# A change to a kernel

A Trainium2 kernel in raw Bass. Each change is traced through the code before it is run; then its result is given, and at the end why.

## The inputs

From the reference program:

~~~python
kernel_name = 'mk_vit_tower_cls_d1_tok_img1024_r4_9d7a92'
~~~

The reference program's inputs, by name, type and shape:

~~~text
x: float32 [64, 96, 96, 3]
cls_tok: float32 [1, 1, 256]
L0_tok_W_proj: float32 [256, 768]
L0_tok_b_proj: float32 [256]
L0_tok_pos_emb: float32 [36, 256]
L0_attn_W_qkv: float32 [256, 768]
L0_attn_b_qkv: float32 [768]
L0_attn_W_out: float32 [256, 256]
L0_attn_b_out: float32 [256]
L0_ffn_w1: float32 [1024, 256]
L0_ffn_conv_w: float32 [1024, 1, 3]
L0_ffn_conv_b: float32 [1024]
L0_ffn_w2: float32 [256, 1024]
~~~

## The kernel

This version passes the check below. Parts that the changes do not touch are left out, as marked.

~~~python
from contextlib import ExitStack
import numpy as np
import concourse.bass as bass
from concourse import mybir
F32 = mybir.dt.float32
BF16 = mybir.dt.bfloat16
ALU = mybir.AluOpType
ACT = mybir.ActivationFunctionType
AX = mybir.AxisListType
IMAGES, SIDE, CHANNELS = 64, 96, 3
PATCH = 16
GRID = SIDE // PATCH
TOKENS = GRID * GRID + 1
E = 256
HEADS = 16
DH = E // HEADS
HIDDEN = 1024
PATCH_DIM = PATCH * PATCH * CHANNELS
STRIP = PATCH * CHANNELS
LN_EPS = 1e-5
QUANT_EPS = 1e-5
QUANT_MAX = 127.0
ATTN_SCALE = E ** -0.5
ROUND = 12582912.0
P = 128
GI = 16
GROUPS = IMAGES // GI
GT = GI * TOKENS
HALF = GT // 2
HI = GI // 2
TILES = -(-GT // P)
ROWS = [min(P, GT - t * P) for t in range(TILES)]
BAND = GI * GRID
PC = PATCH_DIM // P
EC = E // P
HC = HIDDEN // P
PAIRS = GI // 2
SPAN = 64 + TOKENS
HH = HEADS // 2
TRI = 3
TK = TRI * TOKENS
NTRI = -(-HEADS // TRI)
DV = DH + 1
PITCH = TOKENS + 1
BANK = 512
XFILLS = 2 * PC
QFILLS = 8
C_ID, C_ONE = 0, P
C_SUM = 2 * P
C_ALL = C_SUM + HEADS
def triple_start(j):
    return min(TRI * j, HEADS - TRI)
def slot(h):
    return h - triple_start(h // TRI)
def constants():
    c = np.zeros((P, C_ALL), np.float32)
    c[:, C_ID:C_ID + P] = np.eye(P)
    c[:, C_ONE:C_ONE + P] = 1.0
    for h in range(HEADS):
        c[slot(h) * TOKENS:(slot(h) + 1) * TOKENS, C_SUM + h] = 1.0
    return c
PER_GROUP = dict(
    x_left=8 * GRID, x_right=8 * GRID, xt_filled=XFILLS, xt_evac=XFILLS, patch_filled=TILES, h0_added=TILES,
    stats1=TILES, mv1=TILES, var1=1, rstd1=1, xn1=TILES, h0b=TILES, xnt_filled=TILES, xnt_evac=TILES,
    qk_filled=QFILLS, qk_evac=QFILLS, kb=16 * HH, v_filled=TILES, v_ready=TILES, v_stored=32, vblk=16 * HEADS,
    s_filled=PAIRS, mx=PAIRS, sub=PAIRS, probs=PAIRS, pt_filled=PAIRS, pt_evac=PAIRS,
    av_filled=PAIRS, rec=PAIRS, o_ready=PAIRS, ot_filled=PAIRS, ot_evac=PAIRS,
    op_filled=TILES, h1=TILES, stats2=TILES, mv2=TILES, var2=1, rstd2=1, xn2=TILES, am2=TILES,
    clip1=1, inv1=1, sc1=1, q1s=TILES, q1=TILES, q1t_filled=TILES, q1t_evac=TILES, dg1=TILES, rb_filled=TILES,
    rbc=1, g_filled=HC, hs=HC, acc0=HC, acc1=HC, acc2=HC, u=HC, mag=HC, amax=HC, amt_filled=1, am3=2, clip2=1, inv2=1,
    sc2=1, dg2=TILES, sb_filled=TILES, us=HC, q2=HC, y_filled=HC, out_ready=TILES, out_stored=16 * TILES,
)
CREDIT = dict(out_ready=1, out_stored=1)
def build(nc, x, cls_tok, w_proj, b_proj, pos, w_qkv, b_qkv, w_out, b_out, w1, conv_w, conv_b, w2, consts, out):
    ctx = ExitStack()
    with ctx:
        def sb(name, shape, dt=F32):
            return ctx.enter_context(nc.sbuf_tensor(name, shape, dt))
        def sem(name):
            return ctx.enter_context(nc.semaphore(name))
# ... lines 81 to 84 left out
        wqkv = sb("wqkv", [P, EC, 3 * E])
# ... lines 86 to 94 left out
        wstat = sb("wstat", [P, 12])
# ... lines 96 to 99 left out
        mv1 = sb("mv1", [P, TILES, 2])
        small1 = sb("small1", [P, 3, TILES])
# ... lines 102 to 110 left out
        PTW = NTRI * SPAN
# ... lines 112 to 117 left out
        h1 = sb("h1", [P, TILES, E])
        st2 = sb("st2", [P, TILES, 6])
        mv2 = sb("mv2", [P, TILES, 2])
        small2 = sb("small2", [P, 7, TILES])
        xn2 = sb("xn2", [P, TILES, E])
        xn1 = xn2
        q1 = sb("q1", [P, 2, E], BF16)
        q1T = sb("q1T", [P, EC, GT], BF16)
        diag = sb("diag", [P, TILES, P])
        rbc = sb("rbc", [P, GT])
# ... lines 128 to 131 left out
        q2 = sb("q2", [P, HC, GT], BF16)
# ... lines 133 to 139 left out
        ps = ctx.enter_context(nc.psum_tensor("ps", [P, 8 * BANK], F32))
        def bank(b, n=1):
            return ps[:, b * BANK:(b + n) * BANK]
        held = sem("held")
        vscr = nc.dram_tensor("vscr", [GT, E], F32).ap()
        tscr = nc.dram_tensor("tscr", [GT, E], F32).ap()
        S = {name: sem(name) for name in PER_GROUP}
        def upto(name, g, n=None):
            k = PER_GROUP[name]
            return g * k + (k if n is None else n) + CREDIT.get(name, 0)
# ... lines 150 to 159 left out
        def pairs_of(t):
            return -(-(t * P + ROWS[t]) // (2 * TOKENS))
        def mid_order(with_front):
            order = []
            for s in range(PAIRS + 4):
                order += [("project", t) for t in range(TILES) if pairs_of(t) + 3 == s]
                order += [(k, s - d) for k, d in (("scores", 0), ("turn_probs", 1), ("values", 2), ("turn_out", 3))
                          if 0 <= s - d < PAIRS]
                if s == 0:
                    order += [("qk_late", 6), ("qk_late", 7)] + [("residual", t) for t in range(TILES)]
                if with_front and s >= PAIRS + 1:
                    f = 4 * (s - PAIRS - 1)
                    order += [("pixels", i) for i in range(f, f + 4)]
            return order
        def back_order(with_front):
            order = [("load_silu", 0), ("rstd2", 0)] + [("norm2", t) for t in range(TILES)] + [("scale1", 0)]
            order += [("diag1", t) for t in range(TILES)]
            order += [("patch", 0), ("patch", 1)]
            order += [("row_scale1", t) for t in range(TILES)]
            order += [("embed", 0), ("quant1", 0), ("quant1", 1), ("quant1", 2), ("quant1", 3),
                      ("rbc", 0), ("quant1", 4), ("embed", 1), ("expand", 0), ("patch", 2), ("expand", 1)]
            front = {0: [("patch", 3), ("embed", 2)], 1: [("patch", 4), ("embed", 3)],
                     2: [("embed", 4), ("rstd1", 0)],
                     3: [("norm1", t) for t in range(TILES)] + [("turn1", 0), ("turn1", 1)],
                     4: [("turn1", 2), ("turn1", 3), ("turn1", 4), ("qk", 0)],
                     5: [("qk", 1), ("qk", 2)], 6: [("qk", 3), ("vals", 0)],
                     7: [("vals", 1), ("vals", 2)], 8: [("vals", 3), ("vals", 4)]}
            for c in range(HC + 2):
                if 2 <= c + 1 < HC:
                    order.append(("expand", c + 1))
                if c < HC:
                    order.append(("hidden", c))
                if 0 <= c - 1 < HC:
                    order.append(("conv", c - 1))
                if 0 <= c - 2 < HC:
                    order.append(("absmax", c - 2))
                order += front.get(c, [])
            order += [("turn_max", 0), ("scale2", 0), ("qk", 4), ("qk", 5)]
            order += [("diag2", t) for t in range(TILES)] + [("row_scale2", t) for t in range(TILES)]
            order += [("quant2", c) for c in range(HC)] + [("down", c) for c in range(HC)]
            order += [("result", t) for t in range(TILES)]
            return order if with_front else [(k, i) for k, i in order if k not in FRONT_STEPS]
        FRONT_STEPS = {"pixels", "patch", "embed", "rstd1", "norm1", "turn1", "qk", "vals"}
        FRONT0 = [("pixels", i) for i in range(XFILLS)] + [("patch", 0), ("patch", 1), ("embed", 0), ("patch", 2),
                  ("embed", 1), ("patch", 3), ("embed", 2), ("w_sum", 0), ("patch", 4), ("embed", 3), ("w_sum", 1),
                  ("embed", 4), ("rstd1", 0), ("w_scale", 0)]\
            + [("norm1", t) for t in range(TILES)] + [("ternary", 0), ("ternary", 1)] + [("turn1", t) for t in range(TILES)]\
            + [("qk", i) for i in range(4)] + [("vals", t) for t in range(TILES)] + [("qk", 4), ("qk", 5)]\
            + [("turn_weights", 0)]
        def run(engine, steps):
            def play(order, g):
                for name, i in order:
                    if name in steps:
                        steps[name](g + 1 if name in FRONT_STEPS else g, i)
            play(FRONT0, -1)
            with engine.Fori(0, GROUPS - 1) as g:
                play(mid_order(True) + back_order(True), g)
            play(mid_order(False) + back_order(False), GROUPS - 1)
        QK = [(n, m) for m0 in (2, 0) for n in range(2) for m in (m0, m0 + 1)]
        def taps(c, k):
            return hs[:, c % 2, k:k + GI * PITCH].rearrange("p (b n) -> p b n", b=GI)[:, :, 0:TOKENS]
        def hidden_bank(c):
            return 2 * ((c + 1) % 2)
        def project_at(t):
            if t < 2:
                return bank(7)[:, 0:E]
            return bank([2, 3, 0][t - 2])[:, 0:E]
        def down_at(t):
            return bank([0, 1, 6][t // 2])[:, (t % 2) * E:(t % 2 + 1) * E]
        block = ctx.enter_context(nc.Block())
        @block.sync
        def _(sp):
            def load_x(g):
                for wp in range(GRID):
                    sp.dma_start(xr[:, wp, :].rearrange("p (i k) -> p i k", i=PATCH), x_v[g, wp])\
                        .then_inc(S["x_left" if wp < GRID // 2 else "x_right"], 16)
# ... lines 236 to 274 left out
            def outputs(g):
                for t in range(TILES):
                    sp.wait_ge(S["out_ready"], upto("out_ready", g, t + 1))
                    sp.dma_start(out_v[g, t * P:t * P + ROWS[t]], h1[0:ROWS[t], t, :])\
                        .then_inc(S["out_stored"], 16)
# ... lines 280 to 292 left out
        def _(pool):
            for dst in (mv1[:, :, :], mv2[:, :, :], small2[:, :, :], small3[:, :, :]):
                pool.memset(dst, 1.0).then_inc(cleared, 1)
            pool.memset(patT[:, :, :], 0.0).then_inc(cleared, 1)
            pool.memset(small1[:, 2, :], -0.5).then_inc(cleared, 1)
            pool.memset(hs[:, :, :], 0.0).then_inc(cleared, 1)
            pool.memset(vblk[:, :, :, :], 0.0).then_inc(kb_cleared, 1)
            pool.memset(kb[:, :, :, :, :], 0.0).then_inc(kb_cleared, 1)
            pool.wait_ge(cleared, 7)
            pool.wait_ge(ld_cst, 16)
            pool.wait_ge(kb_cleared, 2)
            pool.tensor_scalar(vblk[:, :, :, DH],
                               cst[0:TK, C_SUM:C_ALL].unsqueeze(1).to_broadcast([TK, GI, HEADS]),
                               1.0, 0.0, ALU.mult, ALU.add).then_inc(vones, 1)
            def rstd1(g, _):
                pool.wait_ge(S["mv1"], upto("mv1", g))
                pool.sem_inc(held, 1)
                pool.tensor_scalar(small1[:, 0, :], mv1[:, :, 1], LN_EPS, 0.0, ALU.add, ALU.add).then_inc(S["var1"], 1)
                pool.wait_ge(S["var1"], upto("var1", g))
                pool.tensor_tensor(small1[:, 1, :], small1[:, 0, :], small1[:, 2, :], ALU.pow)\
                    .then_inc(S["rstd1"], 1)
            def residual(g, t):
                r = ROWS[t]
                pool.wait_ge(S["xn1"], upto("xn1", g, t + 1))
                pool.tensor_tensor(h0[0:r, t, :], h0[0:r, t, :], bo[0:r, :], ALU.add).then_inc(S["h0b"], 1)
            def rstd2(g, _):
                pool.wait_ge(S["mv2"], upto("mv2", g))
                pool.sem_inc(held, 1)
                pool.tensor_scalar(small2[:, 0, :], mv2[:, :, 1], LN_EPS, 0.0, ALU.add, ALU.add).then_inc(S["var2"], 1)
                pool.wait_ge(S["var2"], upto("var2", g))
                pool.tensor_tensor(small2[:, 1, :], small2[:, 0, :], small1[:, 2, :], ALU.pow)\
                    .then_inc(S["rstd2"], 1)
            pool.wait_ge(ld_small, 16 * 6)
            run(pool, dict(rstd1=rstd1, residual=residual, rstd2=rstd2))
        @block.scalar
        def _(act):
            act.dma_start(cst[:, :], consts).then_inc(ld_cst, 16)
# ... lines 330 to 346 left out
            def pixels(g, f):
                w, c = divmod(f, PC)
                act.wait_ge(S["xt_filled"], upto("xt_filled", g, f + 1))
                dst = patT[:, c, :].rearrange("p (b n) -> p b n", b=GI)[:, :, 1:TOKENS]\
                    .rearrange("p b (h w) -> p w b h", w=GRID)
                act.activation(dst[:, 3 * w:3 * w + 3],
                               bank(4 + f % 2)[:, 0:3 * BAND].rearrange("p (w b h) -> p w b h", w=3, b=GI),
                               ACT.Copy).then_inc(S["xt_evac"], 1)
            def turn1(g, t):
                act.wait_ge(S["xnt_filled"], upto("xnt_filled", g, t + 1))
                r = ROWS[t]
                act.activation(xlnT[:, :, t * P:t * P + r],
                               bank(4 + t % 2)[:, 0:2 * P].rearrange("p (m q) -> p m q", m=2)[:, :, 0:r], ACT.Copy)\
                    .then_inc(S["xnt_evac"], 1)
            def qk(g, i):
                n, m = QK[i]
                act.wait_ge(S["qk_filled"], upto("qk_filled", g, i + 1))
                dst = qT if m < 2 else kT
                act.activation(dst[:, m % 2, n * HALF:(n + 1) * HALF], bank(4 + i % 2)[:, 0:HALF], ACT.Identity,
                               bias=bqk[:, m:m + 1]).then_inc(S["qk_evac"], 1)
            def scores(g, p):
                act.wait_ge(S["sub"], upto("sub", g, p + 1))
                act.activation(probs[0:SPAN, p % 3], probs[0:SPAN, p % 3], ACT.Exp).then_inc(S["probs"], 1)
            def turn_probs(g, p):
                act.wait_ge(S["pt_filled"], upto("pt_filled", g, p + 1))
                if p >= 2:
                    act.wait_ge(S["av_filled"], upto("av_filled", g, p - 1))
                act.activation(pT[0:TK, p % 2].rearrange("p (a j) q -> p a j q", a=2),
                               bank(4, 2)[0:TK].rearrange("p (a c) -> p a c", a=2)[:, :, 0:3 * SPAN]
                               .rearrange("p a (j q) -> p a j q", j=3), ACT.Copy).then_inc(S["pt_evac"], 1)
# ... lines 377 to 383 left out
                ins.then_inc(S["ot_evac"], 1)
            def quant1(g, t):
                r = ROWS[t]
                if t == 0:
                    act.wait_ge(S["sc1"], upto("sc1", g))
                act.activation(xn2[0:r, t, :], xn2[0:r, t, :], ACT.Copy, scale=small2[0:r, 4, t:t + 1], bias=ROUND)\
                    .then_inc(S["q1s"], 1)
                if t >= 1:
                    turn_quant(g, t - 1)
                if t == TILES - 1:
                    turn_quant(g, t)
            def turn_quant(g, t):
                r = ROWS[t]
                act.wait_ge(S["q1t_filled"], upto("q1t_filled", g, t + 1))
                act.activation(q1T[:, :, t * P:t * P + r],
                               bank(2 + t % 2)[:, 0:P].bitcast(BF16).rearrange("p (m q) -> p m q", m=2)[:, :, 0:r],
                               ACT.Copy).then_inc(S["q1t_evac"], 1)
            def rbc_copy(g, _):
                act.wait_ge(S["rb_filled"], upto("rb_filled", g))
                act.activation(rbc[:, :], bank(0, 2)[:, 0:GT], ACT.Copy).then_inc(S["rbc"], 1)
            def hidden(g, c):
                act.wait_ge(S["hs"], upto("hs", g, c + 1))
                if c >= 3:
                    act.wait_ge(S["amax"], upto("amax", g, c - 2))
                act.activation(acc[:, c % 3].rearrange("p (b n) -> p b n", b=GI), taps(c, 1), ACT.Identity,
                               bias=cb[:, c:c + 1], scale=cw[:, c, 1:2]).then_inc(S["acc0"], 1)
            def conv(g, c):
                act.wait_ge(S["acc2"], upto("acc2", g, c + 1))
                act.activation(u[:, c], acc[:, c % 3], ACT.Silu).then_inc(S["u"], 1)
                act.wait_ge(S["u"], upto("u", g, c + 1))
                act.activation(acc[:, c % 3], u[:, c], ACT.Abs).then_inc(S["mag"], 1)
            def load_silu(g, _):
                act.activation(wstat[:, 8:9], ident[:, 0:1], ACT.Silu)
            run(act, dict(pixels=pixels, turn1=turn1, qk=qk, qk_late=qk, scores=scores, turn_probs=turn_probs,
                          turn_out=turn_out, load_silu=load_silu, quant1=quant1, rbc=rbc_copy, hidden=hidden,
                          conv=conv))
        @block.tensor
        def _(pe):
            def transpose(dst, src):
                n = src.shape[0]
                idt = ident if src.dtype == F32 else identb
                return pe.transpose(dst, src, idt[0:n, 0:n])
# ... lines 426 to 447 left out
            def patch(g, t):
                if t == 0:
                    pe.wait_ge(wpt_ready, 3)
                    pe.wait_ge(S["xt_evac"], upto("xt_evac", g))
                if t >= 2:
                    pe.wait_ge(S["h0_added"], upto("h0_added", g, t - 1))
                r = ROWS[t]
                for c in range(PC):
# ... lines 456 to 466 left out
            def qk(g, i):
# ... lines 468 to 470 left out
                        pe.wait_ge(ld_w, 32)
                    pe.wait_ge(S["xnt_evac"], upto("xnt_evac", g))
                if i >= 2:
                    pe.wait_ge(S["qk_evac"], upto("qk_evac", g, i - 1))
                for k in range(EC):
                    ins = pe.matmul(bank(4 + i % 2)[:, 0:HALF], wqkv[:, k, m * P:(m + 1) * P],
                                    xlnT[:, k, n * HALF:(n + 1) * HALF], start=(k == 0), stop=(k == EC - 1))
                ins.then_inc(S["qk_filled"], 1)
            def vals(g, t):
                r = ROWS[t]
                if t == 0:
                    pe.wait_ge(S["h0_added"], upto("h0_added", g))
                if t >= 2:
                    pe.wait_ge(S["v_ready"], upto("v_ready", g, t - 1))
                for k in range(EC):
                    ins = pe.matmul(bank(6 + t % 2)[0:r, 0:E], xlnT[:, k, t * P:t * P + r], wqkv[:, k, 2 * E:3 * E],
                                    start=(k == 0), stop=(k == EC - 1))
                ins.then_inc(S["v_filled"], 1)
            def sbank(p):
                return 2 * ((p + 1) % 2)
            def scores(g, p):
                if p == 0:
                    pe.wait_ge(S["qk_evac"], upto("qk_evac", g, 6))
                    pe.wait_ge(S["kb"], upto("kb", g))
                if p == PAIRS // 2:
                    pe.wait_ge(S["qk_evac"], upto("qk_evac", g))
                if p == 1:
                    pe.wait_ge(S["out_ready"], upto("out_ready", g, 0))
                if p >= 2:
                    pe.wait_ge(S["sub"], upto("sub", g, p - 1))
                for m in range(EC):
                    for i in range(2):
                        img = 2 * p + i
                        w = 64 if i == 0 else TOKENS
                        ins = pe.matmul(bank(sbank(p) + m)[64 * i:64 * i + w, 0:HALF],
                                        qT[:, m, img * TOKENS:img * TOKENS + w],
                                        kb[:, m, img].rearrange("p h k -> p (h k)"), start=True, stop=True)
                ins.then_inc(S["s_filled"], 1)
            def turn_probs(g, p):
                pe.wait_ge(S["probs"], upto("probs", g, p + 1))
                if p == 0:
                    pe.wait_ge(S["qk_evac"], upto("qk_evac", g))
                if p >= 1:
                    pe.wait_ge(S["pt_evac"], upto("pt_evac", g, p))
                flat = probs[:, p % 3].rearrange("p h k -> p (h k)")
                for j in range(NTRI):
# ... lines 517 to 536 left out
            def turn_out(g, p):
                pe.wait_ge(S["o_ready"], upto("o_ready", g, p + 1))
                if p >= 1:
                    pe.wait_ge(S["ot_evac"], upto("ot_evac", g, p))
                for t in range(2):
                    if p == pairs_of(t):
                        pe.wait_ge(S["h1"], upto("h1", g, t + 1))
                for m in range(EC):
                    ins = transpose(bank(7)[:, m * P:m * P + SPAN], o_tok[0:SPAN, p % 2, m * P:(m + 1) * P])
                ins.then_inc(S["ot_filled"], 1)
            def project(g, t):
                r = ROWS[t]
                pe.wait_ge(S["ot_evac"], upto("ot_evac", g, pairs_of(t)))
                if t == 2:
                    pe.wait_ge(S["sub"], upto("sub", g))
                for k in range(EC):
                    ins = pe.matmul(project_at(t)[0:r], oT[:, k, t * P:t * P + r], wout[:, k, :],
                                    start=(k == 0), stop=(k == EC - 1))
                ins.then_inc(S["op_filled"], 1)
            def quant1(g, t):
                r = ROWS[t]
                pe.wait_ge(S["q1"], upto("q1", g, t + 1))
                if t >= 2:
                    pe.wait_ge(S["q1t_evac"], upto("q1t_evac", g, t - 1))
                view = bank(2 + t % 2)[:, 0:P].bitcast(BF16)
                for m in range(EC):
                    ins = transpose(view[:, m * P:m * P + r], q1[0:r, t % 2, m * P:(m + 1) * P])
                ins.then_inc(S["q1t_filled"], 1)
            def row_scale(g, t, b, ready, filled):
                r = ROWS[t]
                pe.wait_ge(S[ready], upto(ready, g, t + 1))
                pe.matmul(bank(b, 2)[:, t * P:t * P + r], ones[0:r, :], diag[0:r, t, 0:r],
                          start=True, stop=True).then_inc(S[filled], 1)
            def row_scale1(g, t):
                row_scale(g, t, 0, "dg1", "rb_filled")
# ... lines 572 to 583 left out
            def turn_max(g, _):
                pe.wait_ge(S["amax"], upto("amax", g))
                for t in range(TILES):
                    ins = transpose(bank(0, 2)[0:ROWS[t], t * P:(t + 1) * P], amax[:, t * P:t * P + ROWS[t]])
                ins.then_inc(S["amt_filled"], 1)
            def row_scale2(g, t):
                row_scale(g, t, 2, "dg2", "sb_filled")
            def down(g, c):
                pe.wait_ge(S["q2"], upto("q2", g, c + 1))
                for t in range(TILES):
                    r = ROWS[t]
                    ins = pe.matmul(down_at(t)[0:r], q2[:, c, t * P:t * P + r], t2[:, c, :],
                                    start=(c == 0 and t % 2 == 0), stop=(c == HC - 1), skip_group_check=True)
                ins.then_inc(S["y_filled"], 1)
            def w_scale(g, _):
                pe.wait_ge(w_abs, 2)
                pe.matmul(bank(3)[:, 0:2], ones, wstat[:, 0:2], start=True, stop=True).then_inc(w_tot, 1)
# ... lines 601 to 620 left out
        def _(dve):
# ... lines 622 to 643 left out
                dve.bn_aggr(mv1[0:r, t, :], st1[0:r, t, :]).then_inc(S["mv1"], 1)
            def norm1(g, t):
                r = ROWS[t]
                if t == 0:
                    dve.wait_ge(S["rstd1"], upto("rstd1", g))
                dve.tensor_scalar(xn1[0:r, t, :], h0[0:r, t, :], mv1[0:r, t, 0:1], small1[0:r, 1, t:t + 1],
                                  ALU.subtract, ALU.mult).then_inc(S["xn1"], 1)
            def vals(g, t):
                r = ROWS[t]
                if t == 0 and not (isinstance(g, int) and g == 0):
                    dve.wait_ge(S["v_stored"], upto("v_stored", g, 0))
                if t == 0:
                    dve.wait_ge(bv_scaled, 1)
                dve.wait_ge(S["v_filled"], upto("v_filled", g, t + 1))
                dve.scalar_tensor_tensor(out=v[0:r, t, :], in0=bank(6 + t % 2)[0:r, 0:E], scalar=ATTN_SCALE,
                                         in1=bv[0:r, :], op0=ALU.mult, op1=ALU.add)\
                    .then_inc(S["v_ready"], 1)
            def sview(p):
                return bank(2 * ((p + 1) % 2), 2)[0:SPAN].rearrange("p (m c) -> p m c", m=2)[:, :, 0:HALF]\
                    .rearrange("p m (h k) -> p m h k", h=HH)
            def scores(g, p):
                dve.wait_ge(S["s_filled"], upto("s_filled", g, p + 1))
                mx = mxb[0:SPAN, p % 2, :].rearrange("p (m h) -> p m h", m=2)
                dve.tensor_reduce(mx, sview(p), AX.X, ALU.max).then_inc(S["mx"], 1)
                dve.wait_ge(S["mx"], upto("mx", g, p + 1))
                if p >= 3:
                    dve.wait_ge(S["pt_filled"], upto("pt_filled", g, p - 2))
                dst = probs[0:SPAN, p % 3].rearrange("p (m h) k -> p m h k", m=2)
                dve.tensor_tensor(dst, sview(p), mx.unsqueeze(3).to_broadcast([SPAN, 2, HH, TOKENS]),
                                  ALU.subtract).then_inc(S["sub"], 1)
# ... lines 674 to 683 left out
            def project(g, t):
                r = ROWS[t]
                dve.wait_ge(S["op_filled"], upto("op_filled", g, t + 1))
                dve.wait_ge(S["h0b"], upto("h0b", g, t + 1))
                if t == 0:
                    dve.wait_ge(S["out_stored"], upto("out_stored", g, 0))
                dve.tensor_tensor(h1[0:r, t, :], project_at(t)[0:r], h0[0:r, t, :], ALU.add)\
                    .then_inc(S["h1"], 1)
                dve.wait_ge(S["h1"], upto("h1", g, t + 1))
                dve.bn_stats(st2[0:r, t, :], h1[0:r, t, :]).then_inc(S["stats2"], 1)
                dve.wait_ge(S["stats2"], upto("stats2", g, t + 1))
                dve.sem_inc(held, 1)
                dve.bn_aggr(mv2[0:r, t, :], st2[0:r, t, :]).then_inc(S["mv2"], 1)
            def norm2(g, t):
                r = ROWS[t]
                if t == 0:
                    dve.wait_ge(S["rstd2"], upto("rstd2", g))
                dve.tensor_scalar(xn2[0:r, t, :], h1[0:r, t, :], mv2[0:r, t, 0:1], small2[0:r, 1, t:t + 1],
                                  ALU.subtract, ALU.mult).then_inc(S["xn2"], 1)
                if t >= 1:
                    largest(g, t - 1)
                if t == TILES - 1:
                    largest(g, t)
            def largest(g, t):
                r = ROWS[t]
                dve.wait_ge(S["xn2"], upto("xn2", g, t + 1))
                dve.tensor_reduce(small2[0:r, 2, t:t + 1], xn2[0:r, t, :], AX.X, ALU.max,
                                  apply_absolute_value=True).then_inc(S["am2"], 1)
            def quant_scales(g, sm, top, a, names, wcol):
                clip, inv, sc = names
                dve.tensor_scalar(sm[:, a + 1, :], top, QUANT_EPS, None, ALU.max).then_inc(S[clip], 1)
                dve.wait_ge(S[clip], upto(clip, g))
                dve.reciprocal(sm[:, a + 4, :], sm[:, a + 1, :]).then_inc(S[inv], 1)
                dve.tensor_scalar(sm[:, a + 3, :], sm[:, a + 1, :], 1.0 / QUANT_MAX, wstat[:, wcol:wcol + 1],
                                  ALU.mult, ALU.mult)
                dve.wait_ge(S[inv], upto(inv, g))
                dve.tensor_scalar(sm[:, a + 2, :], sm[:, a + 4, :], QUANT_MAX, None, ALU.mult).then_inc(S[sc], 1)
            def scale1(g, _):
                dve.wait_ge(S["am2"], upto("am2", g))
                quant_scales(g, small2, small2[:, 2, :], 2, ("clip1", "inv1", "sc1"), 4)
            def diagonal(t, scale, done):
                r = ROWS[t]
                dve.tensor_scalar(diag[0:r, t, 0:r], ident[0:r, 0:r], scale[0:r, t:t + 1], None, ALU.mult)\
                    .then_inc(S[done], 1)
            def diag1(g, t):
                if t == 0:
                    dve.wait_ge(S["sc1"], upto("sc1", g))
                diagonal(t, small2[:, 5, :], "dg1")
            def diag2(g, t):
                if t == 0:
                    dve.wait_ge(S["sc2"], upto("sc2", g))
                diagonal(t, small3[:, 2, :], "dg2")
            def quant1(g, t):
                r = ROWS[t]
                dve.wait_ge(S["q1s"], upto("q1s", g, t + 1))
                if t >= 2:
                    dve.wait_ge(S["q1t_filled"], upto("q1t_filled", g, t - 1))
                dve.tensor_scalar(q1[0:r, t % 2, :], xn2[0:r, t, :], ROUND, None, ALU.subtract)\
                    .then_inc(S["q1"], 1)
# ... lines 743 to 761 left out
            def absmax(g, c):
                dve.wait_ge(S["mag"], upto("mag", g, c + 1))
                if c >= 1:
                    dve.wait_ge(S["amax"], upto("amax", g, c))
                dve.tensor_tensor(amax[:, :], acc[:, c % 3], amax[:, :] if c else acc[:, c % 3], ALU.max)\
                    .then_inc(S["amax"], 1)
# ... lines 768 to 784 left out
            def quant2(g, c):
                if c == 0:
                    dve.wait_ge(S["sb_filled"], upto("sb_filled", g))
                dve.tensor_tensor(u[:, c], u[:, c], bank(2, 2)[:, 0:GT], ALU.mult).then_inc(S["us"], 1)
                if c >= 1:
                    round2(g, c - 1)
                if c == HC - 1:
                    round2(g, c)
            def round2(g, c):
                dve.wait_ge(S["us"], upto("us", g, c + 1))
                dve.tensor_scalar(q2[:, c], u[:, c], ROUND, ROUND, ALU.add, ALU.subtract).then_inc(S["q2"], 1)
            def result(g, t):
                r = ROWS[t]
                if t == 0:
                    dve.wait_ge(S["y_filled"], upto("y_filled", g))
                dve.scalar_tensor_tensor(out=h1[0:r, t, :], in0=down_at(t)[0:r], scalar=small3[0:r, 3, t:t + 1],
                                         in1=h1[0:r, t, :], op0=ALU.mult, op1=ALU.add).then_inc(S["out_ready"], 1)
            def w_sum(g, k):
                dve.wait_ge((ld_w1, ld_w2)[k], 16)
                dve.tensor_reduce(wstat[:, k:k + 1], (w1_raw, w2_raw)[k], AX.X, ALU.add,
                                  apply_absolute_value=True).then_inc(w_abs, 1)
            def w_scale(g, _):
                dve.wait_ge(w_tot, 1)
                dve.tensor_scalar(wstat[:, 4:6], bank(3)[:, 0:2], 1.0 / (HIDDEN * E), QUANT_EPS,
                                  ALU.mult, ALU.max).then_inc(w_mean, 1)
                dve.wait_ge(w_mean, 1)
                dve.reciprocal(wstat[:, 6:8], wstat[:, 4:6]).then_inc(w_inv, 1)
# ... lines 812 to 833 left out
_INS = ['x', 'cls_tok', 'L0_tok_W_proj', 'L0_tok_b_proj', 'L0_tok_pos_emb', 'L0_attn_W_qkv', 'L0_attn_b_qkv',
        'L0_attn_W_out', 'L0_attn_b_out', 'L0_ffn_w1', 'L0_ffn_conv_w', 'L0_ffn_conv_b', 'L0_ffn_w2']
def kernel(**inputs):
# ... lines 837 to 841 left out
    for name, a in given:
        arrays[f"in_{name}_dram"] = a
        args.append(nc.dram_tensor(f"in_{name}_dram", a.shape, mybir.dt.from_np(a.dtype), kind="ExternalInput").ap())
    args.append(nc.dram_tensor("out_0_dram", (IMAGES, TOKENS, E), F32, kind="ExternalOutput").ap())
# ... lines 846 to 849 left out
~~~

## The check

Each version is built for the chip and then run in the instruction-level simulator with its race detector on. The run must end, and the outputs must be finite and agree with the reference within bounds. A version can fail by a data race, a semaphore race, a deadlock, NaN or inf, wrong values, a read of memory that it has not written, or a refusal by the build. The simulator fills memory that was never written with NaN and refuses most reads of bytes that still belong to an earlier tile.

## Change 1, to the kernel above

~~~diff
--- before.py
+++ after.py
@@ -44,6 +44,7 @@
 PITCH = TOKENS + 1
 BANK = 512
 XFILLS = 2 * PC
+ROUND_ACT = (1, 3, 5)
 QFILLS = 8
 C_ID, C_ONE = 0, P
 C_SUM = 2 * P
@@ -61,14 +62,14 @@
     return c
 PER_GROUP = dict(
     x_left=8 * GRID, x_right=8 * GRID, xt_filled=XFILLS, xt_evac=XFILLS, patch_filled=TILES, h0_added=TILES,
-    stats1=TILES, mv1=TILES, var1=1, rstd1=1, xn1=TILES, h0b=TILES, xnt_filled=TILES, xnt_evac=TILES,
+    stats1=TILES, mv1=TILES, var1=TILES, rstd1=TILES, xn1=TILES, h0b=TILES, xnt_filled=TILES, xnt_evac=TILES,
     qk_filled=QFILLS, qk_evac=QFILLS, kb=16 * HH, v_filled=TILES, v_ready=TILES, v_stored=32, vblk=16 * HEADS,
     s_filled=PAIRS, mx=PAIRS, sub=PAIRS, probs=PAIRS, pt_filled=PAIRS, pt_evac=PAIRS,
     av_filled=PAIRS, rec=PAIRS, o_ready=PAIRS, ot_filled=PAIRS, ot_evac=PAIRS,
-    op_filled=TILES, h1=TILES, stats2=TILES, mv2=TILES, var2=1, rstd2=1, xn2=TILES, am2=TILES,
-    clip1=1, inv1=1, sc1=1, q1s=TILES, q1=TILES, q1t_filled=TILES, q1t_evac=TILES, dg1=TILES, rb_filled=TILES,
+    op_filled=TILES, h1=TILES, stats2=TILES, mv2=TILES, var2=TILES, rstd2=TILES, xn2=TILES, am2=TILES,
+    clip1=2, inv1=2, sc1=2, q1s=TILES, q1=TILES, q1t_filled=TILES, q1t_evac=TILES, dg1=TILES, rb_filled=TILES,
     rbc=1, g_filled=HC, hs=HC, acc0=HC, acc1=HC, acc2=HC, u=HC, mag=HC, amax=HC, amt_filled=1, am3=2, clip2=1, inv2=1,
-    sc2=1, dg2=TILES, sb_filled=TILES, us=HC, q2=HC, y_filled=HC, out_ready=TILES, out_stored=16 * TILES,
+    sc2=1, dg2=TILES, sb_filled=TILES, us=HC, q2=HC - len(ROUND_ACT), q2_act=len(ROUND_ACT), us_up=len(ROUND_ACT), y_filled=TILES, out_ready=TILES, out_stored=16 * TILES,
 )
 CREDIT = dict(out_ready=1, out_stored=1)
 def build(nc, x, cls_tok, w_proj, b_proj, pos, w_qkv, b_qkv, w_out, b_out, w1, conv_w, conv_b, w2, consts, out):
@@ -161,29 +162,33 @@
             return -(-(t * P + ROWS[t]) // (2 * TOKENS))
         def mid_order(with_front):
             order = []
-            for s in range(PAIRS + 4):
-                order += [("project", t) for t in range(TILES) if pairs_of(t) + 3 == s]
-                order += [(k, s - d) for k, d in (("scores", 0), ("turn_probs", 1), ("values", 2), ("turn_out", 3))
-                          if 0 <= s - d < PAIRS]
+            for s in range(PAIRS + 1):
+                if s < PAIRS:
+                    order += [("scores", s)]
+                    if s < 2:
+                        order += [("qk_late", 6 + s)]
+                order += [("project", t) for t in range(2) if pairs_of(t) + 4 == s]
+                order += [(k, s - d) for k, d in (("turn_probs", 1), ("values", 2), ("turn_out", 3)) if s - d >= 0]
                 if s == 0:
-                    order += [("qk_late", 6), ("qk_late", 7)] + [("residual", t) for t in range(TILES)]
-                if with_front and s >= PAIRS + 1:
-                    f = 4 * (s - PAIRS - 1)
-                    order += [("pixels", i) for i in range(f, f + 4)]
-            return order
+                    order += [("residual", t) for t in range(TILES)]
+            order += [("pixels", 0), ("pixels", 1), ("values", 7), ("project", 2), ("norm2", 0), ("turn_out", 6),
+                      ("pixels", 2), ("pixels", 3), ("pixels", 4), ("norm2", 1), ("project", 3), ("pixels", 5),
+                      ("pixels", 6), ("turn_out", 7), ("norm2", 2), ("pixels", 7), ("pixels", 8), ("pixels", 9),
+                      ("project", 4), ("norm2", 3)]
+            return order if with_front else [(k, i) for k, i in order if k not in FRONT_STEPS]
         def back_order(with_front):
-            order = [("load_silu", 0), ("rstd2", 0)] + [("norm2", t) for t in range(TILES)] + [("scale1", 0)]
-            order += [("diag1", t) for t in range(TILES)]
-            order += [("patch", 0), ("patch", 1)]
-            order += [("row_scale1", t) for t in range(TILES)]
-            order += [("embed", 0), ("quant1", 0), ("quant1", 1), ("quant1", 2), ("quant1", 3),
-                      ("rbc", 0), ("quant1", 4), ("embed", 1), ("expand", 0), ("patch", 2), ("expand", 1)]
-            front = {0: [("patch", 3), ("embed", 2)], 1: [("patch", 4), ("embed", 3)],
-                     2: [("embed", 4), ("rstd1", 0)],
-                     3: [("norm1", t) for t in range(TILES)] + [("turn1", 0), ("turn1", 1)],
-                     4: [("turn1", 2), ("turn1", 3), ("turn1", 4), ("qk", 0)],
-                     5: [("qk", 1), ("qk", 2)], 6: [("qk", 3), ("vals", 0)],
-                     7: [("vals", 1), ("vals", 2)], 8: [("vals", 3), ("vals", 4)]}
+            first = range(TILES - 1)
+            order = [("load_silu", 0), ("scale1", 0)] + [("diag1", t) for t in first]
+            order += [("pixels", 10), ("pixels", 11)] + [("row_scale1", t) for t in first]
+            order += [("patch", 0)] + [("quant1", t) for t in first]
+            order += [("norm2", 4), ("scale1", 1), ("diag1", 4), ("patch", 1), ("row_scale1", 4), ("quant1", 4),
+                      ("rbc", 0), ("embed", 0), ("expand", 0), ("expand", 1), ("embed", 1), ("patch", 2)]
+            front = {0: [("embed", 2), ("patch", 3)],
+                     1: [("patch", 4), ("embed", 3), ("norm1", 0), ("turn1", 0)],
+                     2: [("norm1", 1), ("norm1", 2), ("turn1", 1), ("turn1", 2), ("embed", 4)],
+                     3: [("norm1", 3), ("norm1", 4), ("turn1", 3), ("turn1", 4), ("qk", 0)],
+                     4: [("qk", 1), ("qk", 2)], 5: [("qk", 3), ("vals", 0)],
+                     6: [("vals", 1), ("vals", 2)], 7: [("vals", 3), ("vals", 4)], 8: [("qk", 4)], 9: [("qk", 5)]}
             for c in range(HC + 2):
                 if 2 <= c + 1 < HC:
                     order.append(("expand", c + 1))
@@ -194,17 +199,18 @@
                 if 0 <= c - 2 < HC:
                     order.append(("absmax", c - 2))
                 order += front.get(c, [])
-            order += [("turn_max", 0), ("scale2", 0), ("qk", 4), ("qk", 5)]
+            order += [("turn_max", 0), ("scale2", 0)]
             order += [("diag2", t) for t in range(TILES)] + [("row_scale2", t) for t in range(TILES)]
             order += [("quant2", c) for c in range(HC)] + [("down", c) for c in range(HC)]
             order += [("result", t) for t in range(TILES)]
             return order if with_front else [(k, i) for k, i in order if k not in FRONT_STEPS]
-        FRONT_STEPS = {"pixels", "patch", "embed", "rstd1", "norm1", "turn1", "qk", "vals"}
-        FRONT0 = [("pixels", i) for i in range(XFILLS)] + [("patch", 0), ("patch", 1), ("embed", 0), ("patch", 2),
-                  ("embed", 1), ("patch", 3), ("embed", 2), ("w_sum", 0), ("patch", 4), ("embed", 3), ("w_sum", 1),
-                  ("embed", 4), ("rstd1", 0), ("w_scale", 0)]\
-            + [("norm1", t) for t in range(TILES)] + [("ternary", 0), ("ternary", 1)] + [("turn1", t) for t in range(TILES)]\
-            + [("qk", i) for i in range(4)] + [("vals", t) for t in range(TILES)] + [("qk", 4), ("qk", 5)]\
+        FRONT_STEPS = {"pixels", "patch", "embed", "norm1", "turn1", "qk", "vals"}
+        FRONT0 = [("pixels", i) for i in range(XFILLS)] + [
+            ("patch", 0), ("patch", 1), ("embed", 0), ("patch", 2), ("embed", 1), ("norm1", 0), ("turn1", 0),
+            ("patch", 3), ("embed", 2), ("norm1", 1), ("turn1", 1), ("patch", 4), ("embed", 3), ("norm1", 2),
+            ("turn1", 2), ("embed", 4), ("norm1", 3), ("turn1", 3), ("norm1", 4), ("turn1", 4)]\
+            + [("qk", i) for i in range(4)] + [("w_sum", 0), ("w_sum", 1), ("w_scale", 0)]\
+            + [("vals", t) for t in range(TILES)] + [("qk", 4), ("qk", 5), ("ternary", 0), ("ternary", 1)]\
             + [("turn_weights", 0)]
         def run(engine, steps):
             def play(order, g):
@@ -221,11 +227,11 @@
         def hidden_bank(c):
             return 2 * ((c + 1) % 2)
         def project_at(t):
-            if t < 2:
-                return bank(7)[:, 0:E]
-            return bank([2, 3, 0][t - 2])[:, 0:E]
+            return bank([7, 7, 2, 3, 7][t])[:, 0:E]
+        def qk_bank(i):
+            return bank(4 + i % 2 if i < 4 else 4)
         def down_at(t):
-            return bank([0, 1, 6][t // 2])[:, (t % 2) * E:(t % 2 + 1) * E]
+            return bank([6, 7, 5][t // 2])[:, (t % 2) * E:(t % 2 + 1) * E]
         block = ctx.enter_context(nc.Block())
         @block.sync
         def _(sp):
@@ -304,26 +310,26 @@
             pool.tensor_scalar(vblk[:, :, :, DH],
                                cst[0:TK, C_SUM:C_ALL].unsqueeze(1).to_broadcast([TK, GI, HEADS]),
                                1.0, 0.0, ALU.mult, ALU.add).then_inc(vones, 1)
-            def rstd1(g, _):
-                pool.wait_ge(S["mv1"], upto("mv1", g))
+            def rstd1(g, t):
+                pool.wait_ge(S["mv1"], upto("mv1", g, t + 1))
                 pool.sem_inc(held, 1)
-                pool.tensor_scalar(small1[:, 0, :], mv1[:, :, 1], LN_EPS, 0.0, ALU.add, ALU.add).then_inc(S["var1"], 1)
-                pool.wait_ge(S["var1"], upto("var1", g))
-                pool.tensor_tensor(small1[:, 1, :], small1[:, 0, :], small1[:, 2, :], ALU.pow)\
+                pool.tensor_scalar(small1[:, 0, t:t + 1], mv1[:, t, 1:2], LN_EPS, 0.0, ALU.add, ALU.add).then_inc(S["var1"], 1)
+                pool.wait_ge(S["var1"], upto("var1", g, t + 1))
+                pool.tensor_tensor(small1[:, 1, t:t + 1], small1[:, 0, t:t + 1], small1[:, 2, t:t + 1], ALU.pow)\
                     .then_inc(S["rstd1"], 1)
             def residual(g, t):
                 r = ROWS[t]
                 pool.wait_ge(S["xn1"], upto("xn1", g, t + 1))
                 pool.tensor_tensor(h0[0:r, t, :], h0[0:r, t, :], bo[0:r, :], ALU.add).then_inc(S["h0b"], 1)
-            def rstd2(g, _):
-                pool.wait_ge(S["mv2"], upto("mv2", g))
+            def rstd2(g, t):
+                pool.wait_ge(S["mv2"], upto("mv2", g, t + 1))
                 pool.sem_inc(held, 1)
-                pool.tensor_scalar(small2[:, 0, :], mv2[:, :, 1], LN_EPS, 0.0, ALU.add, ALU.add).then_inc(S["var2"], 1)
-                pool.wait_ge(S["var2"], upto("var2", g))
-                pool.tensor_tensor(small2[:, 1, :], small2[:, 0, :], small1[:, 2, :], ALU.pow)\
+                pool.tensor_scalar(small2[:, 0, t:t + 1], mv2[:, t, 1:2], LN_EPS, 0.0, ALU.add, ALU.add).then_inc(S["var2"], 1)
+                pool.wait_ge(S["var2"], upto("var2", g, t + 1))
+                pool.tensor_tensor(small2[:, 1, t:t + 1], small2[:, 0, t:t + 1], small1[:, 2, t:t + 1], ALU.pow)\
                     .then_inc(S["rstd2"], 1)
             pool.wait_ge(ld_small, 16 * 6)
-            run(pool, dict(rstd1=rstd1, residual=residual, rstd2=rstd2))
+            run(pool, dict(embed=rstd1, residual=residual, project=rstd2))
         @block.scalar
         def _(act):
             act.dma_start(cst[:, :], consts).then_inc(ld_cst, 16)
@@ -362,7 +368,7 @@
                 n, m = QK[i]
                 act.wait_ge(S["qk_filled"], upto("qk_filled", g, i + 1))
                 dst = qT if m < 2 else kT
-                act.activation(dst[:, m % 2, n * HALF:(n + 1) * HALF], bank(4 + i % 2)[:, 0:HALF], ACT.Identity,
+                act.activation(dst[:, m % 2, n * HALF:(n + 1) * HALF], qk_bank(i)[:, 0:HALF], ACT.Identity,
                                bias=bqk[:, m:m + 1]).then_inc(S["qk_evac"], 1)
             def scores(g, p):
                 act.wait_ge(S["sub"], upto("sub", g, p + 1))
@@ -384,13 +390,13 @@
                 ins.then_inc(S["ot_evac"], 1)
             def quant1(g, t):
                 r = ROWS[t]
-                if t == 0:
-                    act.wait_ge(S["sc1"], upto("sc1", g))
+                if t in (0, TILES - 1):
+                    act.wait_ge(S["sc1"], upto("sc1", g, 1 + t // (TILES - 1)))
                 act.activation(xn2[0:r, t, :], xn2[0:r, t, :], ACT.Copy, scale=small2[0:r, 4, t:t + 1], bias=ROUND)\
                     .then_inc(S["q1s"], 1)
-                if t >= 1:
+                if 1 <= t < TILES - 1:
                     turn_quant(g, t - 1)
-                if t == TILES - 1:
+                if t >= TILES - 2:
                     turn_quant(g, t)
             def turn_quant(g, t):
                 r = ROWS[t]
@@ -412,11 +418,18 @@
                 act.activation(u[:, c], acc[:, c % 3], ACT.Silu).then_inc(S["u"], 1)
                 act.wait_ge(S["u"], upto("u", g, c + 1))
                 act.activation(acc[:, c % 3], u[:, c], ACT.Abs).then_inc(S["mag"], 1)
+            def quant2(g, c):
+                if c in ROUND_ACT:
+                    n = ROUND_ACT.index(c) + 1
+                    act.wait_ge(S["us"], upto("us", g, c + 1))
+                    act.activation(u[:, c], u[:, c], ACT.Copy, bias=ROUND).then_inc(S["us_up"], 1)
+                    act.wait_ge(S["us_up"], upto("us_up", g, n))
+                    act.activation(q2[:, c], u[:, c], ACT.Copy, bias=-ROUND).then_inc(S["q2_act"], 1)
             def load_silu(g, _):
                 act.activation(wstat[:, 8:9], ident[:, 0:1], ACT.Silu)
             run(act, dict(pixels=pixels, turn1=turn1, qk=qk, qk_late=qk, scores=scores, turn_probs=turn_probs,
                           turn_out=turn_out, load_silu=load_silu, quant1=quant1, rbc=rbc_copy, hidden=hidden,
-                          conv=conv))
+                          conv=conv, quant2=quant2))
         @block.tensor
         def _(pe):
             def transpose(dst, src):
@@ -449,6 +462,8 @@
                 if t == 0:
                     pe.wait_ge(wpt_ready, 3)
                     pe.wait_ge(S["xt_evac"], upto("xt_evac", g))
+                if t == 1 and not (isinstance(g, int) and g == 0):
+                    pe.wait_ge(S["h1"], upto("h1", g, 0))
                 if t >= 2:
                     pe.wait_ge(S["h0_added"], upto("h0_added", g, t - 1))
                 r = ROWS[t]
@@ -471,9 +486,9 @@
                         pe.wait_ge(ld_w, 32)
                     pe.wait_ge(S["xnt_evac"], upto("xnt_evac", g))
                 if i >= 2:
-                    pe.wait_ge(S["qk_evac"], upto("qk_evac", g, i - 1))
+                    pe.wait_ge(S["qk_evac"], upto("qk_evac", g, i - 1 if i < 4 else i))
                 for k in range(EC):
-                    ins = pe.matmul(bank(4 + i % 2)[:, 0:HALF], wqkv[:, k, m * P:(m + 1) * P],
+                    ins = pe.matmul(qk_bank(i)[:, 0:HALF], wqkv[:, k, m * P:(m + 1) * P],
                                     xlnT[:, k, n * HALF:(n + 1) * HALF], start=(k == 0), stop=(k == EC - 1))
                 ins.then_inc(S["qk_filled"], 1)
             def vals(g, t):
@@ -494,8 +509,6 @@
                     pe.wait_ge(S["kb"], upto("kb", g))
                 if p == PAIRS // 2:
                     pe.wait_ge(S["qk_evac"], upto("qk_evac", g))
-                if p == 1:
-                    pe.wait_ge(S["out_ready"], upto("out_ready", g, 0))
                 if p >= 2:
                     pe.wait_ge(S["sub"], upto("sub", g, p - 1))
                 for m in range(EC):
@@ -510,6 +523,7 @@
                 pe.wait_ge(S["probs"], upto("probs", g, p + 1))
                 if p == 0:
                     pe.wait_ge(S["qk_evac"], upto("qk_evac", g))
+                    pe.wait_ge(S["out_ready"], upto("out_ready", g, 0))
                 if p >= 1:
                     pe.wait_ge(S["pt_evac"], upto("pt_evac", g, p))
                 flat = probs[:, p % 3].rearrange("p h k -> p (h k)")
@@ -539,7 +553,7 @@
                 if p >= 1:
                     pe.wait_ge(S["ot_evac"], upto("ot_evac", g, p))
                 for t in range(2):
-                    if p == pairs_of(t):
+                    if p == pairs_of(t) + 1:
                         pe.wait_ge(S["h1"], upto("h1", g, t + 1))
                 for m in range(EC):
                     ins = transpose(bank(7)[:, m * P:m * P + SPAN], o_tok[0:SPAN, p % 2, m * P:(m + 1) * P])
@@ -589,12 +603,16 @@
             def row_scale2(g, t):
                 row_scale(g, t, 2, "dg2", "sb_filled")
             def down(g, c):
-                pe.wait_ge(S["q2"], upto("q2", g, c + 1))
+                if c in ROUND_ACT:
+                    pe.wait_ge(S["q2_act"], upto("q2_act", g, ROUND_ACT.index(c) + 1))
+                else:
+                    pe.wait_ge(S["q2"], upto("q2", g, sum(k not in ROUND_ACT for k in range(c + 1))))
                 for t in range(TILES):
                     r = ROWS[t]
                     ins = pe.matmul(down_at(t)[0:r], q2[:, c, t * P:t * P + r], t2[:, c, :],
                                     start=(c == 0 and t % 2 == 0), stop=(c == HC - 1), skip_group_check=True)
-                ins.then_inc(S["y_filled"], 1)
+                    if c == HC - 1:
+                        ins.then_inc(S["y_filled"], 1)
             def w_scale(g, _):
                 pe.wait_ge(w_abs, 2)
                 pe.matmul(bank(3)[:, 0:2], ones, wstat[:, 0:2], start=True, stop=True).then_inc(w_tot, 1)
@@ -644,8 +662,7 @@
                 dve.bn_aggr(mv1[0:r, t, :], st1[0:r, t, :]).then_inc(S["mv1"], 1)
             def norm1(g, t):
                 r = ROWS[t]
-                if t == 0:
-                    dve.wait_ge(S["rstd1"], upto("rstd1", g))
+                dve.wait_ge(S["rstd1"], upto("rstd1", g, t + 1))
                 dve.tensor_scalar(xn1[0:r, t, :], h0[0:r, t, :], mv1[0:r, t, 0:1], small1[0:r, 1, t:t + 1],
                                   ALU.subtract, ALU.mult).then_inc(S["xn1"], 1)
             def vals(g, t):
@@ -696,38 +713,29 @@
                 dve.bn_aggr(mv2[0:r, t, :], st2[0:r, t, :]).then_inc(S["mv2"], 1)
             def norm2(g, t):
                 r = ROWS[t]
-                if t == 0:
-                    dve.wait_ge(S["rstd2"], upto("rstd2", g))
+                dve.wait_ge(S["rstd2"], upto("rstd2", g, t + 1))
                 dve.tensor_scalar(xn2[0:r, t, :], h1[0:r, t, :], mv2[0:r, t, 0:1], small2[0:r, 1, t:t + 1],
                                   ALU.subtract, ALU.mult).then_inc(S["xn2"], 1)
-                if t >= 1:
-                    largest(g, t - 1)
-                if t == TILES - 1:
-                    largest(g, t)
-            def largest(g, t):
-                r = ROWS[t]
                 dve.wait_ge(S["xn2"], upto("xn2", g, t + 1))
                 dve.tensor_reduce(small2[0:r, 2, t:t + 1], xn2[0:r, t, :], AX.X, ALU.max,
                                   apply_absolute_value=True).then_inc(S["am2"], 1)
-            def quant_scales(g, sm, top, a, names, wcol):
-                clip, inv, sc = names
-                dve.tensor_scalar(sm[:, a + 1, :], top, QUANT_EPS, None, ALU.max).then_inc(S[clip], 1)
-                dve.wait_ge(S[clip], upto(clip, g))
-                dve.reciprocal(sm[:, a + 4, :], sm[:, a + 1, :]).then_inc(S[inv], 1)
-                dve.tensor_scalar(sm[:, a + 3, :], sm[:, a + 1, :], 1.0 / QUANT_MAX, wstat[:, wcol:wcol + 1],
-                                  ALU.mult, ALU.mult)
-                dve.wait_ge(S[inv], upto(inv, g))
-                dve.tensor_scalar(sm[:, a + 2, :], sm[:, a + 4, :], QUANT_MAX, None, ALU.mult).then_inc(S[sc], 1)
-            def scale1(g, _):
-                dve.wait_ge(S["am2"], upto("am2", g))
-                quant_scales(g, small2, small2[:, 2, :], 2, ("clip1", "inv1", "sc1"), 4)
+            def scale1(g, part):
+                ts = slice(0, TILES - 1) if part == 0 else slice(TILES - 1, TILES)
+                top, clip, sc, back, inv = (small2[:, k, ts] for k in range(2, 7))
+                dve.wait_ge(S["am2"], upto("am2", g, ts.stop))
+                dve.tensor_scalar(clip, top, QUANT_EPS, None, ALU.max).then_inc(S["clip1"], 1)
+                dve.wait_ge(S["clip1"], upto("clip1", g, part + 1))
+                dve.reciprocal(inv, clip).then_inc(S["inv1"], 1)
+                dve.tensor_scalar(back, clip, 1.0 / QUANT_MAX, wstat[:, 4:5], ALU.mult, ALU.mult)
+                dve.wait_ge(S["inv1"], upto("inv1", g, part + 1))
+                dve.tensor_scalar(sc, inv, QUANT_MAX, None, ALU.mult).then_inc(S["sc1"], 1)
             def diagonal(t, scale, done):
                 r = ROWS[t]
                 dve.tensor_scalar(diag[0:r, t, 0:r], ident[0:r, 0:r], scale[0:r, t:t + 1], None, ALU.mult)\
                     .then_inc(S[done], 1)
             def diag1(g, t):
-                if t == 0:
-                    dve.wait_ge(S["sc1"], upto("sc1", g))
+                if t in (0, TILES - 1):
+                    dve.wait_ge(S["sc1"], upto("sc1", g, 1 + t // (TILES - 1)))
                 diagonal(t, small2[:, 5, :], "dg1")
             def diag2(g, t):
                 if t == 0:
@@ -786,7 +794,7 @@
                 if c == 0:
                     dve.wait_ge(S["sb_filled"], upto("sb_filled", g))
                 dve.tensor_tensor(u[:, c], u[:, c], bank(2, 2)[:, 0:GT], ALU.mult).then_inc(S["us"], 1)
-                if c >= 1:
+                if c >= 1 and c - 1 not in ROUND_ACT:
                     round2(g, c - 1)
                 if c == HC - 1:
                     round2(g, c)
@@ -795,8 +803,8 @@
                 dve.tensor_scalar(q2[:, c], u[:, c], ROUND, ROUND, ALU.add, ALU.subtract).then_inc(S["q2"], 1)
             def result(g, t):
                 r = ROWS[t]
-                if t == 0:
-                    dve.wait_ge(S["y_filled"], upto("y_filled", g))
+                if t % 2 == 0:
+                    dve.wait_ge(S["y_filled"], upto("y_filled", g, min(t + 2, TILES)))
                 dve.scalar_tensor_tensor(out=h1[0:r, t, :], in0=down_at(t)[0:r], scalar=small3[0:r, 3, t:t + 1],
                                          in1=h1[0:r, t, :], op0=ALU.mult, op1=ALU.add).then_inc(S["out_ready"], 1)
             def w_sum(g, k):
~~~

### Trace

1. Hunks in order.
- Constants: `ROUND_ACT = (1, 3, 5)`. PER_GROUP gives `var1`, `rstd1`, `var2`, `rstd2` TILES each, and `clip1`, `inv1`, `sc1` 2 each. `q2` becomes 5, `q2_act` and `us_up` are new with 3, and `y_filled` becomes TILES.
- `mid_order`, `back_order`, `FRONT0`: projects, norms, pixels, qk and weight steps move.
- `project_at` gives banks 7, 7, 2, 3, 7. `qk_bank` gives 4, 5, 4, 5, then 4. `down_at` gives banks 6, 7, 5.
- Pool: rstd1 and rstd2 run per tile, hung on `embed` and `project`.
- ACT: qk bank, quant1 waits, a new `quant2` on `u` and `q2`.
- PE: patch(1) waits `h1`; the qk wait changes; the `out_ready` wait moves from scores(1) to turn_probs(0); the turn_out wait on `h1` moves by one; down's waits and increments change.
- DVE: norm1, norm2, scale1, diag1, quant2 and result waits; `largest` and `quant_scales` are removed.

2. Sizes. TOKENS = 37, GT = 592, ROWS = 128, 128, 128, 128, 80, PAIRS = 8, HC = 8. `pairs_of(t)` is ceil(128/74) = 2, ceil(256/74) = 4, ceil(384/74) = 6, ceil(512/74) = 7 and 592/74 = 8.

3. Semaphore counts per group. `rstd1` increments once per embed step and there are 5 of them, which matches TILES; `rstd2` increments once per project step, also 5. scale1 runs as parts 0 and 1, so `clip1`, `inv1` and `sc1` reach 2. `y_filled` rises only at c = 7, once per tile, so 5. On ACT, `q2_act` and `us_up` each rise 3 times. On DVE, round2 runs for c - 1 = 0, 2, 4, 6 and then 7, so `q2` rises 5 times. These agree with PER_GROUP.

4. down's waits. For c = 0 the sum is 1; for c = 2 it is 2; c = 4 gives 3; c = 6 gives 4; c = 7 gives 5. For c = 1, 3, 5 the index gives `q2_act` 1, 2, 3. The DVE emission order 0, 2, 4, 6, 7 matches, so each wait names its own column block.

5. ACT quant2. Does `u[:, c]` get read before DVE's multiply lands? `act.wait_ge(S["us"], upto("us", g, c + 1))` closes that, and `us_up` closes the ACT read after write with n = 1, 2, 3. DVE skips round2 for those c, so nobody else writes `q2[:, c]` for them. A Copy with an immediate bias is legal on ScalarE by the form the passing quant1 already has.

6. scale1 in parts. `ts` is 0:4, then 4:5. Planes 2 to 6 of small2 are top, clip, sc, back, inv, the same planes as a = 2 gave. `am2` is awaited to 4, then 5. In back_order norm2(4) stands before scale1(1), so the second wait can be met. diag1 reads `back` after a wait on `sc1`, and `back` is issued before the sc instruction. The later wait on `inv` does not itself cover `back`; VectorE is an in-order queue whose DRAIN does not make a read after write safe, per the Trainium skill's VectorE page, but diag1's wait on `sc1` is for the increment of an instruction (sc) issued after `back`, so it covers `back` too. The old `quant_scales` had the same instruction order, so this point is not new.

7. Removal of `quant_scales`. Does anything still call it? The printed caller was scale1. scale2 is left out, so whether it calls the name is not decided here.

8. Placement of projects against turn_out. In the old order, `("project", t)` came first at s = pairs_of(t) + 3, ahead of turn_out(s - 3) = turn_out(pairs_of(t)). For t = 0, s = 5: turn_out(0) and turn_out(1) had been issued, and project(0) waits `ot_evac` to 2. That covers every earlier use of bank 7.

9. The new order puts project(t) for t < 2 at s = pairs_of(t) + 4, after scores(s) where s < PAIRS. For t = 0 that is s = 6. On PE the tail of s = 5 is turn_probs(4), values(3), turn_out(2); s = 6 opens with scores(6), then project(0). So turn_out(2) now stands before project(0). Does project(0) wait for turn_out(2)'s evacuation?

10. The wait in project is untouched: `pe.wait_ge(S["ot_evac"], upto("ot_evac", g, pairs_of(t)))`, which for t = 0 is a count of 2, meaning turn_out(0) and turn_out(1). turn_out(2)'s evacuation makes the count 3. PE's turn_out(2) itself waited `ot_evac` to 2, so project(0)'s wait is already met when it is reached.

11. Do the bytes meet? turn_out writes `bank(7)[:, m * P:m * P + SPAN]`, SPAN = 101, so columns 0:101 and 128:229 of bank 7. project_at(0) is `bank([7, 7, 2, 3, 7][t])[:, 0:E]`, columns 0:256 on 128 partitions, with start set on k = 0. The overlap is complete. ACT's turn_out copy is partly left out, but its `ot_evac` increment is the release that PE's next turn_out waits for on this bank.

12. Could another wait order it? Between turn_out(2) and project(0) on PE stands scores(6) alone. It is printed in full: at p = 6 it waits `sub` to 5, that is DVE's subtract for pairs 0 to 4. That subtract chain needs scores and `pt_filled` events, none of which follows ACT's copy of turn_out(2). `ot_evac` at 3 is first awaited by PE in turn_out(3), after project(0). Nothing closes it.

13. project(1) is at s = 8. turn_out(4) was issued at s = 7, its evacuation makes the count 5, and project(1) waits to 4. The same gap appears again. The changed line `if p == pairs_of(t) + 1` protects only the opposite direction: turn_out(3) and turn_out(5) against DVE's reading of the project result.

14. The remaining projects. project(2) and project(3) use banks 2 and 3, and project(2) waits `sub` to 8. project(4) in bank 7 waits `ot_evac` to 8, and turn_out(7) is the last, so it is ordered. patch(1) has a new `h1` wait at bank 7's release. qk for i = 4, 5, 6, 7 in bank 4 waits the full preceding count i, so one bank suffices.

15. Weighing. The unordered pair is ACT's read of bank 7 for turn_out(2) against PE's project(0) matmul into the same bank and columns. It occurs in the first group and again for project(1). The PSUM page of the Trainium skill makes such simultaneous access by two engines a collision. It needs no unseen wait to hold, since project and scores are printed whole. An unseen caller of `quant_scales` would be a build failure, but no printed line shows one. The forecast is that the race detector reports a PSUM race on bank 7.

Verdict before the run: it fails with a data race (chance of passing: 6 in 100).

### Result

The version failed with a data race.

~~~text
PsumBankConflict: PSUM bank conflict (core 0): Activation READ(ps) and the earlier PE WRITE(ps) both use PSUM bank 7, partitions 0-31, and nothing orders them: the earlier instruction is PE instruction #261 and engine Activation is only synchronized with PE instructions through #255.
Prior Instruction I-1305 :  PE Matmult out=[dt.float32@ps_set+3584:[[4096, 128], [1, 256]]] in=[dt.float32@wout_set+256:[[512, 128], [1, 256]], dt.float32@xlnT_set+592:[[1184, 128], [1, 128]]] start_tensor_calc=False stop_tensor_calc=True tile_size=(128, 128) tile_position=(0, 0)  update:S[op_filled]++1
Current Instruction I-534 : ACT Activation wait:S[ot_filled]>=R[Activation_tmp_500] out=[dt.float32@xlnT_set+148:[[1184, 128], [592, 2], [1, 37]]] in=[dt.float32@ps_set+3584:[[4096, 128], [128, 2], [1, 37]], 0, 1, 0] func=ActivationFunctionType.Copy 
~~~

## Trying a fix

Steps 9 to 13 found this. The PE write in bank 7 (`op_filled`, weight offset 256) is project(0), k = 1; the Activation read (output offset 148 = 2 * 74) evacuates turn_out(2). Projects 0 and 1 must wait one `ot_evac` more, 3 and 5.

~~~diff
--- before.py
+++ after.py
@@ -561,5 +561,5 @@
             def project(g, t):
                 r = ROWS[t]
-                pe.wait_ge(S["ot_evac"], upto("ot_evac", g, pairs_of(t)))
+                pe.wait_ge(S["ot_evac"], upto("ot_evac", g, pairs_of(t) + (1 if t < 2 else 0)))
                 if t == 2:
                     pe.wait_ge(S["sub"], upto("sub", g))
~~~

Counts 3 and 5 cover exactly the turn_out steps already issued before project(0) and project(1), so the Activation copies can finish and no cycle arises. project(2), project(3) and project(4) keep 6, 7 and 8, which their places satisfy. The remaining risk is a second fault in the many moved steps and bank changes, some resting on left-out waits; the printed waits traced here look ordered. Chance of passing: 85 in 100.

The patched version passed the check.

The run confirms that waits of 3 and 5 pass the check; it was not run on a chip. The patch cures the fault: the bank must be released before it is written, so only an unsafe overlap goes, and all of change 1 stays. The count of 5 for project(1) rests on the code, since no run tested it alone.

## Why change 1 failed

The next write to a reused bank must be ordered after the bank's latest reader, by its own wait or through others; this comes from the code and the message. In the first kernel project(0) stood ahead of turn_out(2), so a count of `pairs_of(t)` covered every earlier copy. On a chip the matmul could overwrite the transpose before ACT reads it, and the Trainium skill's PSUM page makes such an overlap a `PSUM_COLLISION` with wrong reads (not run).

The trace in hindsight. The forecast before the first run was right, and by the right cause. Steps 9 to 13 decided it and hold. The message reports the pair in step 15 for project(0); the same gap for project(1) was not reported but follows from the code, and the patched version closes it too. The doubt in step 7 is settled: the patched version differs in one wait only and passes, so scale2 does not need the removed `quant_scales`. The patch(1) remark in step 14 rests on a bank that the printed lines do not show.

To carry over. When a step that writes a shared PSUM bank moves later in an issue order, recount its release wait against the last use of that bank now issued before it, unless other waits already order that use's reader before the write; here one more turn_out had slipped ahead while the count stayed `pairs_of(t)`.
